# A change to a kernel

A Trainium2 kernel in Tile for eight cores. Each change is traced through the code before it is run; then its result is given, and at the end why.

## The inputs

From the reference program:

~~~python
kernel_name = 'mk_vit_tower_postln_d1_tok_img256_r4_fcc871'
~~~

The reference program's inputs, by name, type and shape, before any split over the cores:

~~~text
x: bfloat16 [8, 64, 128, 64]
L0_tok_W: bfloat16 [64, 1152]
L0_attn_Q: bfloat16 [8, 64, 64]
L0_attn_E: bfloat16 [8, 64, 64]
L0_ffn_Wr: bfloat16 [64, 8]
L0_ffn_br: bfloat16 [8]
L0_ffn_W1: bfloat16 [8, 64, 64]
L0_ffn_b1: bfloat16 [8, 64]
L0_ffn_g1: bfloat16 [8, 64]
L0_ffn_be1: bfloat16 [8, 64]
L0_ffn_m1: bfloat16 [8, 64]
L0_ffn_v1: bfloat16 [8, 64]
L0_ffn_W2: bfloat16 [8, 64, 64]
L0_ffn_b2: bfloat16 [8, 64]
L0_ffn_g2: bfloat16 [8, 64]
L0_ffn_be2: bfloat16 [8, 64]
L0_ffn_m2: bfloat16 [8, 64]
L0_ffn_v2: bfloat16 [8, 64]
L0_ffn_Wo: bfloat16 [8, 64, 64]
L0_ffn_bo: bfloat16 [8, 64]
~~~

## The kernel

This version passes the check below.

~~~python
import ml_dtypes
import numpy as np
from concourse import bass, mybir
from concourse.libnrt import PhysicalAddress, get_dma_mask_from_physical, logical_to_physical_core_id
BF = mybir.dt.bfloat16
F32 = mybir.dt.float32
AF = mybir.ActivationFunctionType
OP = mybir.AluOpType
ET = mybir.EngineType
AX = mybir.AxisListType
NARM = 512
LN_EPS = 1e-5
BN_EPS = 1e-3
def input_shard_spec():
    return {"x": (None, None, None, ("core_a", "core_b", "hbm"))}
def _consts():
    eye = np.eye(128)
    e64 = np.eye(64)
    half = np.arange(128) // 64
    same = (half[:, None] == half[None, :]).astype(np.float64)
    cen64 = e64 - 1.0 / 64
    f = np.concatenate([np.arange(9), np.arange(9)])
    p = np.arange(16)
    ang = 2 * np.pi * f[:, None] * p[None, :] / 16
    dft = np.where(np.arange(18)[:, None] < 9, np.cos(ang), -np.sin(ang)) / 4
    d4 = np.zeros((128, 64))
    for ob in range(4):
        d4[ob * 18 : ob * 18 + 18, ob * 16 : ob * 16 + 16] = dft
    ii = np.concatenate([e64, e64], axis=0)
    c1 = np.concatenate([d4, ii, ii, eye], axis=1)
    u = np.arange(128) % 64
    mask = (u[:, None] <= np.arange(64)[None, :]).astype(np.float64)
    em = np.zeros((128, 4, 8))
    for g in range(4):
        em[:64, g, 2 * g] = 1
        em[64:, g, 2 * g + 1] = 1
    cc = np.concatenate([cen64, cen64], 0)
    c2 = np.concatenate([mask, cc / 2, same / 64, cc, em.reshape(128, 32), np.ones((128, 128))], axis=1)
    mi = np.zeros((8, 128, 8, 128))
    for pid in range(8):
        mi[pid, :, :pid, :] = np.concatenate([ii, ii], 1)[:, None, :]
    b = lambda a: np.ascontiguousarray(a.astype(ml_dtypes.bfloat16))
    return b(c1), b(c2), b(mi.reshape(8, 128, 1024))
def kernel(tc, ins, outs):
    nc = tc.nc
    out = outs[0]
    G = [list(range(8))]
    c1_np, c2_np, mi_np = _consts()
    c1_d = nc.inline_tensor(c1_np, name="c_one")
    c2_d = nc.inline_tensor(c2_np, name="c_two")
    mi_d = nc.inline_tensor(mi_np, name="c_mi")
    with (
        tc.sbuf_pool(name="sb", bufs=1) as sb,
        tc.psum_pool(name="ps", bufs=8) as pp,
        tc.manual_schedule(engines={ET.PE, ET.DVE, ET.Activation, ET.SP}),
    ):
        cnt = [0]
        def T(shape, dt=BF, name=None):
            return sb.tile(shape, dt, name=name)
        def P(shape=(128, 512), dt=F32):
            cnt[0] += 1
            return pp.tile(list(shape), dt, name=f"ps{cnt[0]}", tag="ps")
        def mm(o, lhsT, rhs, start=True, stop=True, skip=True):
            return nc.tensor.matmul(o, lhsT=lhsT, rhs=rhs, start=start, stop=stop, skip_group_check=skip)
        def flat(ap):
            n = len(ap.shape) - 1
            names = " ".join("abcdef"[:n])
            return ap.rearrange(f"p {names} -> p ({names})")
        v, s, gps = nc.vector, nc.scalar, nc.gpsimd
        D, A = v.tensor_copy, s.copy
        H = [slice(0, 64), slice(64, 128)]
        w16 = T([72, 16, 64], name="w16")
        W = ins["L0_tok_W"].rearrange("(oo ob) (k c) -> (ob k) oo c", ob=4, k=18)
        xs = T([128, 4, 136, 8], name="xs")
        xin = ins["x"].rearrange("(b h) c t v -> b (h c) (t v)", h=2)
        c1 = T([128, 320], name="c1")
        qd = T([128, 8, 64], name="qd")
        q_in = ins["L0_attn_Q"].rearrange("h i j -> i h j")
        e_n = T([64, 8, 64], name="e_n")
        c2 = T([128, 480], name="c2")
        mi = T([128, 8, 128], name="mi")
        w1r = T([128, 8, 64], name="w1r")
        w1_in = ins["L0_ffn_W1"].rearrange("e d h -> d e h")
        w2b = T([128, 4, 128], name="w2b")
        w2_in = ins["L0_ffn_W2"].rearrange("(g e) h k -> e h g k", e=2)
        wo = T([128, 4, 64], name="wo")
        wr = T([128, 8], name="wr")
        br = T([1, 8], name="br")
        bo = T([8, 64], name="bo")
        vec = T([40, 128], name="vec")
        xl = lambda eng, b4: eng.dma_start(out=flat(xs[:, b4, 0:128, :]), in_=xin[b4])
        nc.sync.dma_start(out=w16[:, 0:8, :], in_=W[:, 0:8])
        s.dma_start(out=w16[:, 8:16, :], in_=W[:, 8:16])
        nc.sync.dma_start(out=c1[:], in_=c1_d[:, :])
        xl(s, 0)
        xl(nc.sync, 1)
        xl(s, 2)
        xl(nc.sync, 3)
        s.preload_act_table_set("natural_log_exp_and_others")
        nc.sync.dma_start(out=qd[H[0]], in_=q_in)
        nc.sync.dma_start(out=qd[H[1]], in_=q_in)
        nc.sync.dma_start(out=c2[:], in_=c2_d[:, :])
        pid = nc.sync.partition_id()
        nc.sync.dma_start(out=mi[:].rearrange("p r m -> p (r m)"), in_=mi_d[bass.ds(pid, 1), :, :].rearrange("o p r -> (o p) r"))
        nc.sync.dma_start(out=e_n[:], in_=ins["L0_attn_E"].rearrange("h i j -> i h j"))
        d4, dup, ident = c1[0:72, 0:64], c1[:, 64:192], c1[:, 192:320]
        mask, cen_h, ones, cen2 = c2[:, 0:64], c2[:, 64:128], c2[:, 128:256], c2[:, 256:320]
        emask = c2[:, 320:352].rearrange("p (g e) -> p g e", g=4)
        onesf = c2[:, 352:480]
        names = ["b1", "g1", "be1", "m1", "v1", "b2", "g2", "be2", "m2", "v2"]
        for i, n in enumerate(names):
            (gps if i < 6 else nc.sync).dma_start(out=vec[4 * i : 4 * i + 4, :], in_=ins["L0_ffn_" + n].rearrange("(g e) h -> g (e h)", g=4))
        evs = [T([128, 8, 256], name=f"ev2_{hf}") for hf in range(2)]
        warm = T([128, 512], name="warm")
        v.memset(warm[:], 0.0)
        eps_ln = T([128, 1], F32, name="eps_ln")
        v.memset(eps_ln[:], LN_EPS)
        eps_bn = T([128, 1], F32, name="eps_bn")
        v.memset(eps_bn[:], BN_EPS)
        v.memset(w2b[:], 0.0)
        g0b = T([128, 2, 4, 2, 128], name="g0b")
        v.memset(g0b[:], 0.0)
        for e in evs:
            v.memset(e[:], 0.0)
        nc.sync.dma_start(out=w1r[H[0]], in_=w1_in)
        nc.sync.dma_start(out=w1r[H[1]], in_=w1_in)
        nc.sync.dma_start(out=w2b[H[0], :, 0:64], in_=w2_in[0])
        nc.sync.dma_start(out=w2b[H[1], :, 64:128], in_=w2_in[1])
        nc.sync.dma_start(out=wo[:], in_=ins["L0_ffn_Wo"].rearrange("(g e) k d -> (e k) g d", e=2))
        nc.sync.dma_start(out=wr[H[0], :], in_=ins["L0_ffn_Wr"][:, :])
        nc.sync.dma_start(out=wr[H[1], :], in_=ins["L0_ffn_Wr"][:, :])
        nc.sync.dma_start(out=br[:], in_=ins["L0_ffn_br"].rearrange("(o e) -> o e", o=1))
        nc.sync.dma_start(out=bo[:], in_=ins["L0_ffn_bo"][:, :])
        def warmup(n, cols=512):
            wps = P()
            for _ in range(n):
                mm(wps[:, 0:cols], warm[:, 0:128], warm[:, 0:cols])
        warmup(6)
        wt2 = T([128, 16, 16, 4], name="wt2")
        for ib in range(2):
            wp = P((128, 8, 64))
            for o in range(8):
                for d in range(2):
                    mm(wp[H[d], o, :], w16[:, ib * 8 + o, :], d4)
            (D if ib == 0 else A)(wt2[:, :, ib * 8 : ib * 8 + 8, :], wp[:].rearrange("c oo (ob p) -> c p oo ob", ob=4))
        warmup(1)
        warmup(1, 256)
        z = T([128, 2, 2, 128], name="z")
        sn = T([128, 4, 2, 64], name="sn")
        st2 = T([128, 2, 4, 128], name="st2")
        def conv(bp):
            for par in range(2):
                b4 = 2 * bp + par
                gps.tensor_copy(xs[:, b4, 128:136, :], xs[:, b4, 127:128, :].to_broadcast([128, 8, 8]))
            zt = [P((128, 128)) for _ in range(2)]
            for p in range(16):
                for par in range(2):
                    for hf in range(2):
                        mm(zt[hf][H[par], :], flat(wt2[H[hf], p]), xs[H[hf], 2 * bp + par, p : p + 121 : 8, :].rearrange("p n v -> p v n"), start=p == 0, stop=p == 15)
            return zt
        def zevac(bp, zt):
            D(z[:, 0, bp, :], zt[0][:])
            A(z[:, 1, bp, :], zt[1][:])
        def dups(bp):
            dp = [P((128, 2, 128)) for _ in range(2)]
            for par in range(2):
                mm(dp[par][:], dup[H[par], :], z[H[par], :, bp, :])
            return dp
        def dups_evac(bp, dp):
            for par in range(2):
                (D if par == 0 else A)(st2[:, :, 2 * bp + par, :], dp[par][:])
        def tokens(bp):
            sp = P((128, 2, 2, 64))
            for hf in range(2):
                mm(sp[:, hf], z[:, hf, bp, :], ident, start=hf == 0)
            return sp
        def tokens_evac(bp, sp):
            D(sn[:, 2 * bp : 2 * bp + 2].rearrange("p a h i -> p h a i"), sp[:])
        qs = T([128, 4, 2, 512], name="qs")
        def queries(bp, hq):
            qp = [P((128, 2, 256)) for _ in range(2)]
            for k in range(2):
                for hf in range(2):
                    hp = 2 * hq + k
                    mm(qp[hf][:, k], flat(qd[H[hf], 2 * hp : 2 * hp + 2, :]), flat(st2[H[hf], hf, 2 * bp : 2 * bp + 2, :]), start=k == 0)
            return qp
        def queries_evac(bp, hq, qp, engs):
            for hf in range(2):
                engs[hf](qs[:, 2 * hq : 2 * hq + 2, hf, bp * 256 : bp * 256 + 256], qp[hf][:])
        at = T([128, 2, 2, 2, 512], name="at")
        def scores(hf, bp):
            ab = [P((128, 2, 4, 64)) for _ in range(2)]
            for bb in range(2):
                for sub in range(2):
                    b4 = bp * 2 + bb
                    c0 = b4 * 128 + sub * 64
                    for h2 in range(2):
                        mm(ab[h2][H[sub], bb], st2[H[h2], hf, b4, sub * 64 : sub * 64 + 64], qs[H[h2], :, hf, c0 : c0 + 64], start=bb == 0)
            return ab
        def scores_evac(hf, bp, ab, pool):
            for h2 in range(2):
                dst = at[:, hf, bp, h2, :].rearrange("p (x t) -> p x t", t=64)
                mk = mask.unsqueeze(1).to_broadcast([128, 8, 64])
                if h2 == 1 and pool:
                    raw = T([128, 512], name=f"raw{hf}{bp}")
                    A(raw[:], flat(ab[h2][:]))
                    gps.tensor_tensor(dst, raw[:].rearrange("p (x t) -> p x t", t=64), mk, OP.mult)
                else:
                    v.tensor_tensor(dst, ab[h2][:].rearrange("p b h t -> p (b h) t"), mk, OP.mult)
        zt = conv(0)
        zevac(0, zt)
        warmup(1)
        dp = dups(0)
        dups_evac(0, dp)
        zt = conv(1)
        sp0 = tokens(0)
        q0 = queries(0, 0)
        zevac(1, zt)
        tokens_evac(0, sp0)
        q1 = queries(0, 1)
        queries_evac(0, 0, q0, (A, D))
        dp = dups(1)
        sp = tokens(1)
        vec_t = P((128, 40))
        mm(vec_t[:], vec[:], ident[0:40, 0:40])
        tokens_evac(1, sp)
        dups_evac(1, dp)
        warmup(1)
        gp = P((128, 4, 64))
        for b4 in range(4):
            for hf in range(2):
                mm(gp[H[hf], b4, :], sn[:, b4, hf, :], sn[:, b4, hf, :], start=b4 == 0)
        gc = T([128, 256], name="gc")
        D(gc[:], flat(gp[:]))
        vt = T([128, 10, 4], F32, name="vt")
        A(flat(vt[:]), vec_t[:])
        queries_evac(0, 1, q1, (A, A))
        sv = T([128, 2, 4], F32, name="sv")
        tv_ = T([128, 2, 4], F32, name="tv_")
        v5 = vt[:].rearrange("p (l k) g -> p l k g", l=2)
        s.activation(sv[:], v5[:, :, 4, :], AF.Ln, bias=eps_bn[:])
        every = T([128, 8, 256], name="every")
        with tc.collective(replica_groups=G, shared_outs=[every[:]], sems=1, stream="gram") as cc:
            (recv,) = cc.sems
            cc.remote_dma_broadcast_einops(every[:], gc[:], remote_sem=recv, repeat="R p f -> S p R f")
            cc.wait_inc(recv, 16, acquire=[every[:]])
        ab = scores(0, 0)
        q0 = queries(1, 0)
        scores_evac(0, 0, ab, True)
        s.activation(sv[:], sv[:], AF.Exp, scale=-0.5)
        queries_evac(1, 0, q0, (A, A))
        ab = scores(1, 0)
        q1 = queries(1, 1)
        gs = P((128, 4, 2, 64))
        for b4 in range(4):
            for hf in range(2):
                for h2 in range(2):
                    mm(gs[H[h2], b4, hf], sn[0:64, b4, hf, :], sn[0:64, b4, hf, :], start=b4 == 0 and hf == 0)
        scores_evac(1, 0, ab, False)
        wom = T([128, 4], F32, name="wom")
        v.tensor_reduce(wom[:], wo[:], AX.X, OP.add)
        bom = T([8, 1], F32, name="bom")
        v.tensor_reduce(bom[:], bo[:], AX.X, OP.add)
        v.tensor_scalar_mul(bom[:], bom[:], -1.0 / 64)
        queries_evac(1, 1, q1, (A, A))
        pf = [P((128, 4, 64)) for _ in range(2)]
        for r in range(8):
            for hf in range(2):
                mm(flat(pf[hf][:]), mi[H[hf], r, :], every[H[hf], r, :], start=r == 0, stop=r == 7)
        og = T([128, 4, 2, 64], name="og")
        A(flat(og[:]), flat(gs[:]))
        def g0_evac(hf, sub):
            for h2 in range(2):
                dst = g0b[H[h2], sub, :, hf, h2 * 64 : h2 * 64 + 64]
                if sub == 0:
                    A(dst, pf[hf][H[h2]])
                else:
                    v.tensor_tensor(dst, pf[hf][H[h2]], og[H[h2], :, hf, :], OP.add)
        ab = scores(0, 1)
        ep = P((128, 4, 64))
        for hp in range(4):
            for h2 in range(2):
                mm(ep[H[h2], hp], e_n[:, 2 * hp + h2, :], cen2[0:64, :], start=hp == 0)
        epair = T([128, 4, 64], name="epair")
        g0_evac(0, 0)
        g0_evac(1, 1)
        g0_evac(1, 0)
        g0_evac(0, 1)
        scores_evac(0, 1, ab, False)
        A(epair[:], ep[:])
        sd = T([128, 2, 4, 128], name="sd")
        gps.tensor_mul(sv[:], sv[:], v5[:, :, 1, :])
        for l in range(2):
            gps.tensor_tensor(sd[:, l], ident.unsqueeze(1).to_broadcast([128, 4, 128]), sv[:, l, :].unsqueeze(2).to_broadcast([128, 4, 128]), OP.mult)
        gps.tensor_sub(tv_[:], v5[:, :, 0, :], v5[:, :, 3, :])
        gps.tensor_mul(tv_[:], tv_[:], sv[:])
        gps.tensor_add(tv_[:], tv_[:], v5[:, :, 2, :])
        nt2 = T([128, 4], F32, name="nt2")
        gps.tensor_scalar_mul(nt2[:], tv_[:, 1, :], -1.0)
        t2b = T([128, 4, 8], name="t2b")
        gps.tensor_tensor(t2b[:], emask, tv_[:, 1, :].unsqueeze(2).to_broadcast([128, 4, 8]), OP.mult)
        gps.tensor_scalar_mul(wom[:], wom[:], 1.0 / 64)
        woc = T([128, 4, 64], name="woc")
        gps.tensor_tensor(woc[:], wo[:], wom[:].unsqueeze(2).to_broadcast([128, 4, 64]), OP.subtract)
        wr8 = T([128, 8], name="wr8")
        s.mul(wr8[:], wr[:], 0.125)
        w2s = T([128, 4, 128], name="w2s")
        w1s = T([128, 8, 64], name="w1s")
        cvec = T([8, 2, 64], name="cvec")
        def ffn_params_a(l):
            w, wr_ = ((w1s, w1r), (w2s, w2b))[l]
            sp_ = P()
            mm(sp_[:], onesf, flat(sd[:, l]))
            v.tensor_tensor(flat(w[:]), sp_[:], flat(wr_[:]), OP.mult)
        def ffn_params_c():
            cv = P((8, 2, 64))
            for hf in range(2):
                gs_ = (0, 1) if hf == 0 else (0, 1, 3)
                for g in gs_:
                    mm(cv[:, hf], t2b[:, g, :], woc[:, g, :], start=hf == 0 and g == 0, stop=g == gs_[-1])
            for hf in range(2):
                v.scalar_tensor_tensor(cvec[:, hf], bo[:], bom[:], cv[:, hf], OP.add, OP.add)
        bt = T([128, 4, 2, 512], name="bt")
        h1 = T([128, 512], name="h1")
        def b_local(bp, hf):
            bk = [P((128, 2, 4, 64)) for _ in range(2)]
            for bb in range(2):
                for sub in range(2):
                    for h2 in range(2):
                        mm(bk[sub][H[h2], bb], sn[H[sub], bp * 2 + bb, hf, :], at[H[sub], hf, bp, h2, bb * 256 : bb * 256 + 256], start=bb == 0, stop=False)
            return bk
        def b_prefix(bp, hf, bk):
            for sub in range(2):
                for bb in range(2):
                    b4 = bp * 2 + bb
                    c0 = b4 * 128 + sub * 64
                    mm(bk[sub][:, bb], g0b[:, sub, b4, hf, :], qs[:, :, hf, c0 : c0 + 64], start=False)
        def b_evac(bp, hf, bk):
            for sub in range(2):
                dst = bt[:, :, hf, :].rearrange("p hp (b sb t) -> p sb b hp t", sb=2, b=4)[:, sub, bp * 2 : bp * 2 + 2]
                (A if sub == 0 else D)(dst, bk[sub][:])
        b0 = b_local(0, 0)
        b1 = b_local(0, 1)
        b_prefix(0, 0, b0)
        ab = scores(1, 1)
        b_evac(0, 0, b0)
        b_prefix(0, 1, b1)
        scores_evac(1, 1, ab, True)
        b_evac(0, 1, b1)
        b0 = b_local(1, 0)
        b_prefix(1, 0, b0)
        b1 = b_local(1, 1)
        def yproj(bp):
            c0 = bp * 256
            yp = P((128, 256))
            for hf in range(2):
                mm(yp[H[hf], :], cen_h, flat(st2[:, hf, bp * 2 : bp * 2 + 2, :]), start=True, stop=False)
            for hp in range(4):
                for hf in range(2):
                    mm(yp[H[hf], :], epair[:, hp, :], bt[:, hp, hf, c0 : c0 + 256], start=False, stop=hp == 3)
            return yp
        lnt = [[T([128, 256], dt, name=f"{n}{bp}") for n, dt in (("sq", BF), ("lv", F32), ("rs", F32))] for bp in range(2)]
        def ln_a(bp, yp):
            sq, lv, rs = lnt[bp]
            s.activation(sq[:], yp[:], AF.Square)
        def ln_m(bp):
            sq, lv, rs = lnt[bp]
            vp1 = P((128, 256))
            mm(vp1[:], ones, sq[:])
            return vp1
        def ln_b(bp, yp, vp1):
            sq, lv, rs = lnt[bp]
            s.activation(lv[:], vp1[:], AF.Ln, bias=eps_ln[:])
            s.activation(rs[:], lv[:], AF.Exp, scale=-0.5)
            v.tensor_tensor(h1[:, bp * 256 : bp * 256 + 256], yp[:], rs[:], OP.mult)
        b_evac(1, 0, b0)
        b_prefix(1, 1, b1)
        b_evac(1, 1, b1)
        y0 = yproj(0)
        ln_a(0, y0)
        y1 = yproj(1)
        vp0 = ln_m(0)
        ln_a(1, y1)
        vp1 = ln_m(1)
        ffn_params_a(0)
        warmup(4)
        ln_b(0, y0, vp0)
        ln_b(1, y1, vp1)
        a1 = T([128, 2, 4, 512], name="a1")
        h2t = T([128, 2, 4, 512], name="h2t")
        def layer1(g, hf, eng):
            zp = P()
            mm(zp[:], flat(w1s[H[hf], 2 * g : 2 * g + 2, :]), h1[H[hf], :])
            def evac():
                b1 = tv_[:, 0, g : g + 1]
                if eng is A:
                    s.activation(a1[:, hf, g, :], zp[:], AF.Relu, bias=b1)
                else:
                    v.tensor_scalar(a1[:, hf, g, :], zp[:], b1, 0.0, OP.add, OP.max)
            return evac
        def layer2(g, hf):
            zp = P()
            mm(zp[:], w2s[:, g, :], a1[:, hf, g, :])
            return zp
        t4 = lambda ap: ap.rearrange("p (b t) -> p b t", b=4)
        wb = lambda g: wbc[:, g, :].unsqueeze(1).to_broadcast([128, 4, 128])
        h2r = T([128, 2, 2, 512], name="h2r")
        def l2_relu(g, hf, zp):
            s.activation(h2r[:, hf, g - 2, :], zp[:], AF.Relu, bias=tv_[:, 1, g : g + 1])
        def l2_mul(g, hf, eng=v):
            eng.tensor_tensor(t4(h2t[:, hf, g, :]), t4(h2r[:, hf, g - 2, :]), wb(g), OP.mult)
        def l2_max(g, hf, zp):
            v.scalar_tensor_tensor(t4(h2t[:, hf, g, :]), t4(zp[:]), nt2[:, g : g + 1], wb(g), OP.max, OP.mult)
        def oproj(hf):
            ph = H[hf]
            yp = P((128, 256))
            for l in range(4):
                mm(yp[:, l * 64 : l * 64 + 64], flat(wtl[:, l]), cvec[:, hf], start=l == 0, stop=False)
            for l in range(4):
                mm(yp[:, l * 64 : l * 64 + 64], h1[ph, :].rearrange("p (m l) -> p l m", l=4)[:, l, :], cen2[ph, :], start=False, stop=False)
            go = (1, 0, 2, 3) if hf == 0 else (0, 1, 3, 2)
            for g in go:
                for l in range(4):
                    mm(yp[:, l * 64 : l * 64 + 64], h2t[:, hf, g, :].rearrange("p (m l) -> p l m", l=4)[:, l, :], woc[:, g, :], start=False, stop=g == go[3])
            return yp
        t64 = lambda ap: ap.rearrange("p (l d) -> p l d", l=4)
        l2t = [(T([128, 256], F32, name=f"sq2_{hf}"), T([128, 4], F32, name=f"vs{hf}"), T([128, 4], F32, name=f"rs2_{hf}"), T([128, 256], name=f"o{hf}")) for hf in range(2)]
        def ln2_a(hf, yp):
            sq, vs, rs, o = l2t[hf]
            s.activation(sq[:], yp[:], AF.Square)
            v.tensor_reduce(vs[:], t64(sq[:]), AX.X, OP.add)
        def ln2_b(hf, yp):
            sq, vs, rs, o = l2t[hf]
            s.activation(vs[:], vs[:], AF.Ln, bias=eps_ln[:], scale=1.0 / 64)
            s.activation(rs[:], vs[:], AF.Exp, scale=-0.5)
            v.tensor_tensor(t64(o[:]), t64(yp[:]), rs[:].unsqueeze(2).to_broadcast([128, 4, 64]), OP.mult)
        gathered = []
        def phys(arm, rank):
            base = arm.logical - arm.logical % 8
            return logical_to_physical_core_id(base + rank, arm.node_id_4, trn_type="TRN2")
        def gather(hf):
            ev2 = evs[hf]
            o = l2t[hf][3]
            with tc.collective(replica_groups=G, shared_outs=[ev2[:]], sems=1, stream=f"out{hf}") as cc:
                (recv,) = cc.sems
                for arm in tc.SwitchCoreId([ET.Pool], n=NARM):
                    r = arm.logical % 8
                    dst = phys(arm, 0)
                    pa = PhysicalAddress.from_phys(dst, node_id=arm.node_id_4)
                    cc.remote_dma(
                        ev2[:, r, :],
                        o[:],
                        remote_sem=recv,
                        pid=pa.pnc,
                        routing_id=pa.rid,
                        dma_engine_mask=get_dma_mask_from_physical(arm.pa.phys, dst),
                    )
                    if r == 0:
                        total = sum(bin(get_dma_mask_from_physical(phys(arm, k), dst)).count("1") for k in range(8))
                        cc.wait_inc(recv, total, acquire=[ev2[:]])
            gathered.append(ev2)
        lg = P((128, 8))
        mm(lg[:], onesf[0:1, :], br[:], start=True, stop=False)
        for b4 in range(4):
            mm(lg[:], h1[:, b4 * 128 : b4 * 128 + 128], wr8[:], start=False, stop=b4 == 3)
        e20 = layer1(2, 0, D)
        e30 = layer1(3, 0, A)
        e10 = layer1(1, 0, A)
        e00 = layer1(0, 0, D)
        nmx = T([128, 1], F32, name="nmx")
        v.tensor_reduce(nmx[:], lg[:], AX.X, OP.max, negate=True)
        ex = T([128, 8], F32, name="ex")
        es = T([128, 1], F32, name="es")
        s.activation(ex[:], lg[:], AF.Exp, bias=nmx[:], accum_out=es[:])
        e20()
        e30()
        e10()
        ri = T([128, 1], F32, name="ri")
        v.reciprocal(ri[:], es[:])
        ffn_params_a(1)
        wx = T([128, 8, 64], name="wx")
        v.tensor_scalar(wx[:], ex[:].unsqueeze(2).to_broadcast([128, 8, 64]), ri[:], None, OP.mult)
        z20 = layer2(2, 0)
        l2_relu(2, 0, z20)
        z30 = layer2(3, 0)
        l2_relu(3, 0, z30)
        wbp = P((128, 4, 128))
        for g in range(4):
            mm(wbp[:, g, :], flat(wx[:, 2 * g : 2 * g + 2, :]), ident, start=g == 0)
        wtp = P((8, 128))
        mm(wtp[:], wx[:, :, 0], ident)
        e00()
        z10 = layer2(1, 0)
        z00 = layer2(0, 0)
        wbc = T([128, 4, 128], name="wbc")
        D(wbc[:], wbp[:])
        wt = T([8, 128], name="wt")
        wtl = T([8, 4, 4, 32], name="wtl")
        A(wt[:], wtp[:])
        gps.tensor_copy(wtl[:], wt[:].rearrange("e (t l) -> e l t", l=4).unsqueeze(2).to_broadcast([8, 4, 4, 32]))
        l2_mul(2, 0, gps)
        l2_mul(3, 0, gps)
        e01 = layer1(0, 1, A)
        e11 = layer1(1, 1, A)
        e21 = layer1(2, 1, A)
        l2_max(1, 0, z10)
        e01()
        l2_max(0, 0, z00)
        e11()
        e31 = layer1(3, 1, A)
        e21()
        z01 = layer2(0, 1)
        e31()
        l2_max(0, 1, z01)
        z11 = layer2(1, 1)
        l2_max(1, 1, z11)
        ffn_params_c()
        z21 = layer2(2, 1)
        l2_relu(2, 1, z21)
        z31 = layer2(3, 1)
        l2_max(3, 1, z31)
        l2_mul(2, 1)
        yo0 = oproj(0)
        ln2_a(0, yo0)
        ln2_b(0, yo0)
        gather(0)
        yo1 = oproj(1)
        ln2_a(1, yo1)
        ln2_b(1, yo1)
        gather(1)
        ov = out.rearrange("(b f) (r th l) d -> f b th r (l d)", f=2, r=8, l=4)
        for hf in range(2):
            for b in range(4):
                (nc.sync if hf == 0 or b % 2 == 0 else s).dma_start(out=ov[hf, b], in_=gathered[hf][b * 32 : b * 32 + 32, :, :])
~~~

## The check

Each version is built for the chip and then run in the instruction-level simulator with its race detector on. The run must end, and the outputs must be finite and agree with the reference within bounds. A version can fail by a data race, a semaphore race, a deadlock, NaN or inf, wrong values, a read of memory that it has not written, or a refusal by the build. The simulator fills memory that was never written with NaN and refuses most reads of bytes that still belong to an earlier tile. Tile gives a tile its slot at its first write; tiles of one tag take their slots in the order in which the code first writes them, while other ready work may be reordered; a deadlock over slots is found when the kernel is built.

## Change 1, to the kernel above

~~~diff
--- before.py
+++ after.py
@@ -87,7 +87,7 @@
         wr = T([128, 8], name="wr")
         br = T([1, 8], name="br")
         bo = T([8, 64], name="bo")
-        vec = T([40, 128], name="vec")
+        vec = T([8, 5, 128], name="vec")
         xl = lambda eng, b4: eng.dma_start(out=flat(xs[:, b4, 0:128, :]), in_=xin[b4])
         nc.sync.dma_start(out=w16[:, 0:8, :], in_=W[:, 0:8])
         s.dma_start(out=w16[:, 8:16, :], in_=W[:, 8:16])
@@ -109,7 +109,7 @@
         onesf = c2[:, 352:480]
         names = ["b1", "g1", "be1", "m1", "v1", "b2", "g2", "be2", "m2", "v2"]
         for i, n in enumerate(names):
-            (gps if i < 6 else nc.sync).dma_start(out=vec[4 * i : 4 * i + 4, :], in_=ins["L0_ffn_" + n].rearrange("(g e) h -> g (e h)", g=4))
+            (gps if i < 6 else nc.sync).dma_start(out=vec[i // 5 * 4 : i // 5 * 4 + 4, i % 5, :], in_=ins["L0_ffn_" + n].rearrange("(g e) h -> g (e h)", g=4))
         evs = [T([128, 8, 256], name=f"ev2_{hf}") for hf in range(2)]
         warm = T([128, 512], name="warm")
         v.memset(warm[:], 0.0)
@@ -118,8 +118,7 @@
         eps_bn = T([128, 1], F32, name="eps_bn")
         v.memset(eps_bn[:], BN_EPS)
         v.memset(w2b[:], 0.0)
-        g0b = T([128, 2, 4, 2, 128], name="g0b")
-        v.memset(g0b[:], 0.0)
+        g0s = T([128, 2, 2, 4, 64], name="g0s")
         for e in evs:
             v.memset(e[:], 0.0)
         nc.sync.dma_start(out=w1r[H[0]], in_=w1_in)
@@ -209,6 +208,12 @@
                     v.tensor_tensor(dst, ab[h2][:].rearrange("p b h t -> p (b h) t"), mk, OP.mult)
         zt = conv(0)
         zevac(0, zt)
+        rsv = T([8, 128], F32, name="rsv")
+        srow = T([8, 128], name="srow")
+        trow = T([8, 128], name="trow")
+        tmp8 = T([8, 128], F32, name="tmp8")
+        tv_ = T([128, 2, 4], F32, name="tv_")
+        nt2 = T([128, 4], F32, name="nt2")
         warmup(1)
         dp = dups(0)
         dups_evac(0, dp)
@@ -221,8 +226,6 @@
         queries_evac(0, 0, q0, (A, D))
         dp = dups(1)
         sp = tokens(1)
-        vec_t = P((128, 40))
-        mm(vec_t[:], vec[:], ident[0:40, 0:40])
         tokens_evac(1, sp)
         dups_evac(1, dp)
         warmup(1)
@@ -232,76 +235,60 @@
                 mm(gp[H[hf], b4, :], sn[:, b4, hf, :], sn[:, b4, hf, :], start=b4 == 0)
         gc = T([128, 256], name="gc")
         D(gc[:], flat(gp[:]))
-        vt = T([128, 10, 4], F32, name="vt")
-        A(flat(vt[:]), vec_t[:])
-        queries_evac(0, 1, q1, (A, A))
-        sv = T([128, 2, 4], F32, name="sv")
-        tv_ = T([128, 2, 4], F32, name="tv_")
-        v5 = vt[:].rearrange("p (l k) g -> p l k g", l=2)
-        s.activation(sv[:], v5[:, :, 4, :], AF.Ln, bias=eps_bn[:])
+        s.activation(rsv[:], vec[:, 4, :], AF.Ln, bias=eps_bn[0:8])
+        A(qs[:, 2:4, 0, 0:256], q1[0][:])
+        s.activation(rsv[:], rsv[:], AF.Exp, scale=-0.5)
+        A(qs[:, 2:4, 1, 0:256], q1[1][:])
         every = T([128, 8, 256], name="every")
         with tc.collective(replica_groups=G, shared_outs=[every[:]], sems=1, stream="gram") as cc:
             (recv,) = cc.sems
             cc.remote_dma_broadcast_einops(every[:], gc[:], remote_sem=recv, repeat="R p f -> S p R f")
             cc.wait_inc(recv, 16, acquire=[every[:]])
-        ab = scores(0, 0)
         q0 = queries(1, 0)
-        scores_evac(0, 0, ab, True)
-        s.activation(sv[:], sv[:], AF.Exp, scale=-0.5)
-        queries_evac(1, 0, q0, (A, A))
-        ab = scores(1, 0)
         q1 = queries(1, 1)
-        gs = P((128, 4, 2, 64))
-        for b4 in range(4):
-            for hf in range(2):
+        ab00 = scores(0, 0)
+        ab10 = scores(1, 0)
+        queries_evac(1, 0, q0, (D, A))
+        queries_evac(1, 1, q1, (D, A))
+        scores_evac(0, 0, ab00, True)
+        ab01 = scores(0, 1)
+        scores_evac(1, 0, ab10, True)
+        ab11 = scores(1, 1)
+        scores_evac(0, 1, ab01, True)
+        gs = P((128, 2, 4, 64))
+        for hf in range(2):
+            for b4 in range(4):
                 for h2 in range(2):
-                    mm(gs[H[h2], b4, hf], sn[0:64, b4, hf, :], sn[0:64, b4, hf, :], start=b4 == 0 and hf == 0)
-        scores_evac(1, 0, ab, False)
+                    mm(gs[H[h2], hf, b4], sn[0:64, b4, hf, :], sn[0:64, b4, hf, :], start=b4 == 0 and hf == 0)
+        og = T([128, 2, 256], name="og")
+        A(flat(og[:]), flat(gs[:]))
+        scores_evac(1, 1, ab11, True)
+        pf = [P((128, 4, 64)) for _ in range(2)]
+        for r in range(8):
+            for hf in range(2):
+                mm(flat(pf[hf][:]), mi[H[hf], r, :], every[H[hf], r, :], start=r == 0, stop=r == 7)
+        ep = P((128, 4, 64))
+        for hp in range(4):
+            for h2 in range(2):
+                mm(ep[H[h2], hp], e_n[:, 2 * hp + h2, :], cen2[0:64, :], start=hp == 0)
+        epair = T([128, 4, 64], name="epair")
+        for hf in range(2):
+            A(flat(g0s[:, 0, hf]), flat(pf[hf][:]))
+            v.tensor_tensor(flat(g0s[:, 1, 1 - hf]), flat(pf[1 - hf][:]), og[:, 1 - hf, :], OP.add)
+        A(epair[:], ep[:])
+        gps.tensor_tensor(srow[:], rsv[:], vec[:, 1, :], OP.mult)
+        gps.tensor_tensor(tmp8[:], vec[:, 0, :], vec[:, 3, :], OP.subtract)
+        gps.tensor_tensor(tmp8[:], tmp8[:], srow[:], OP.mult)
+        gps.tensor_tensor(trow[:], tmp8[:], vec[:, 2, :], OP.add)
         wom = T([128, 4], F32, name="wom")
         v.tensor_reduce(wom[:], wo[:], AX.X, OP.add)
         bom = T([8, 1], F32, name="bom")
         v.tensor_reduce(bom[:], bo[:], AX.X, OP.add)
         v.tensor_scalar_mul(bom[:], bom[:], -1.0 / 64)
-        queries_evac(1, 1, q1, (A, A))
-        pf = [P((128, 4, 64)) for _ in range(2)]
-        for r in range(8):
-            for hf in range(2):
-                mm(flat(pf[hf][:]), mi[H[hf], r, :], every[H[hf], r, :], start=r == 0, stop=r == 7)
-        og = T([128, 4, 2, 64], name="og")
-        A(flat(og[:]), flat(gs[:]))
-        def g0_evac(hf, sub):
-            for h2 in range(2):
-                dst = g0b[H[h2], sub, :, hf, h2 * 64 : h2 * 64 + 64]
-                if sub == 0:
-                    A(dst, pf[hf][H[h2]])
-                else:
-                    v.tensor_tensor(dst, pf[hf][H[h2]], og[H[h2], :, hf, :], OP.add)
-        ab = scores(0, 1)
-        ep = P((128, 4, 64))
-        for hp in range(4):
-            for h2 in range(2):
-                mm(ep[H[h2], hp], e_n[:, 2 * hp + h2, :], cen2[0:64, :], start=hp == 0)
-        epair = T([128, 4, 64], name="epair")
-        g0_evac(0, 0)
-        g0_evac(1, 1)
-        g0_evac(1, 0)
-        g0_evac(0, 1)
-        scores_evac(0, 1, ab, False)
-        A(epair[:], ep[:])
-        sd = T([128, 2, 4, 128], name="sd")
-        gps.tensor_mul(sv[:], sv[:], v5[:, :, 1, :])
-        for l in range(2):
-            gps.tensor_tensor(sd[:, l], ident.unsqueeze(1).to_broadcast([128, 4, 128]), sv[:, l, :].unsqueeze(2).to_broadcast([128, 4, 128]), OP.mult)
-        gps.tensor_sub(tv_[:], v5[:, :, 0, :], v5[:, :, 3, :])
-        gps.tensor_mul(tv_[:], tv_[:], sv[:])
-        gps.tensor_add(tv_[:], tv_[:], v5[:, :, 2, :])
-        nt2 = T([128, 4], F32, name="nt2")
-        gps.tensor_scalar_mul(nt2[:], tv_[:, 1, :], -1.0)
-        t2b = T([128, 4, 8], name="t2b")
-        gps.tensor_tensor(t2b[:], emask, tv_[:, 1, :].unsqueeze(2).to_broadcast([128, 4, 8]), OP.mult)
         gps.tensor_scalar_mul(wom[:], wom[:], 1.0 / 64)
         woc = T([128, 4, 64], name="woc")
         gps.tensor_tensor(woc[:], wo[:], wom[:].unsqueeze(2).to_broadcast([128, 4, 64]), OP.subtract)
+        t2b = T([128, 4, 8], name="t2b")
         wr8 = T([128, 8], name="wr8")
         s.mul(wr8[:], wr[:], 0.125)
         w2s = T([128, 4, 128], name="w2s")
@@ -310,8 +297,15 @@
         def ffn_params_a(l):
             w, wr_ = ((w1s, w1r), (w2s, w2b))[l]
             sp_ = P()
-            mm(sp_[:], onesf, flat(sd[:, l]))
+            for g in range(4):
+                mm(sp_[:, g * 128 : g * 128 + 128], ident[0:8, l * 4 + g : l * 4 + g + 1].to_broadcast([8, 128]), srow[:], start=g == 0)
             v.tensor_tensor(flat(w[:]), sp_[:], flat(wr_[:]), OP.mult)
+        def ffn_params_t():
+            tp = P((128, 8))
+            mm(tp[:], trow[:], ident[0:8, 0:8])
+            A(flat(tv_[:]), tp[:])
+            gps.tensor_scalar_mul(nt2[:], tv_[:, 1, :], -1.0)
+            gps.tensor_tensor(t2b[:], emask, tv_[:, 1, :].unsqueeze(2).to_broadcast([128, 4, 8]), OP.mult)
         def ffn_params_c():
             cv = P((8, 2, 64))
             for hf in range(2):
@@ -334,7 +328,8 @@
                 for bb in range(2):
                     b4 = bp * 2 + bb
                     c0 = b4 * 128 + sub * 64
-                    mm(bk[sub][:, bb], g0b[:, sub, b4, hf, :], qs[:, :, hf, c0 : c0 + 64], start=False)
+                    for h2 in range(2):
+                        mm(bk[sub][H[h2], bb], g0s[H[h2], sub, hf, b4, :], qs[H[h2], :, hf, c0 : c0 + 64], start=False)
         def b_evac(bp, hf, bk):
             for sub in range(2):
                 dst = bt[:, :, hf, :].rearrange("p hp (b sb t) -> p sb b hp t", sb=2, b=4)[:, sub, bp * 2 : bp * 2 + 2]
@@ -342,14 +337,16 @@
         b0 = b_local(0, 0)
         b1 = b_local(0, 1)
         b_prefix(0, 0, b0)
-        ab = scores(1, 1)
         b_evac(0, 0, b0)
+        b2 = b_local(1, 0)
         b_prefix(0, 1, b1)
-        scores_evac(1, 1, ab, True)
         b_evac(0, 1, b1)
-        b0 = b_local(1, 0)
-        b_prefix(1, 0, b0)
-        b1 = b_local(1, 1)
+        b_prefix(1, 0, b2)
+        b_evac(1, 0, b2)
+        b3 = b_local(1, 1)
+        b_prefix(1, 1, b3)
+        b_evac(1, 1, b3)
+        ffn_params_t()
         def yproj(bp):
             c0 = bp * 256
             yp = P((128, 256))
@@ -373,17 +370,15 @@
             s.activation(lv[:], vp1[:], AF.Ln, bias=eps_ln[:])
             s.activation(rs[:], lv[:], AF.Exp, scale=-0.5)
             v.tensor_tensor(h1[:, bp * 256 : bp * 256 + 256], yp[:], rs[:], OP.mult)
-        b_evac(1, 0, b0)
-        b_prefix(1, 1, b1)
-        b_evac(1, 1, b1)
         y0 = yproj(0)
         ln_a(0, y0)
+        ffn_params_a(0)
         y1 = yproj(1)
         vp0 = ln_m(0)
         ln_a(1, y1)
+        ffn_params_a(1)
         vp1 = ln_m(1)
-        ffn_params_a(0)
-        warmup(4)
+        ffn_params_c()
         ln_b(0, y0, vp0)
         ln_b(1, y1, vp1)
         a1 = T([128, 2, 4, 512], name="a1")
@@ -477,7 +472,6 @@
         e10()
         ri = T([128, 1], F32, name="ri")
         v.reciprocal(ri[:], es[:])
-        ffn_params_a(1)
         wx = T([128, 8, 64], name="wx")
         v.tensor_scalar(wx[:], ex[:].unsqueeze(2).to_broadcast([128, 8, 64]), ri[:], None, OP.mult)
         z20 = layer2(2, 0)
@@ -514,7 +508,6 @@
         l2_max(0, 1, z01)
         z11 = layer2(1, 1)
         l2_max(1, 1, z11)
-        ffn_params_c()
         z21 = layer2(2, 1)
         l2_relu(2, 1, z21)
         z31 = layer2(3, 1)
~~~

### Trace

1. Hunks in order.
- `vec` becomes [8,5,128]; its ten DMAs target `vec[i // 5 * 4 : ..., i % 5, :]`.
- `g0b` and its memset go; `g0s` [128,2,2,4,64] comes.
- `rsv`, `srow`, `trow`, `tmp8` are new; `tv_`, `nt2` are declared earlier.
- The `vec_t` transpose, `vt`, `sv`, `sd` go.
- `scores`/`queries` are reordered; every `scores_evac` uses the Pool path.
- `gs`/`og` are relaid as (hf, b4); `pf` goes to `g0s` in four copies.
- `ffn_params_a` selects rows of `srow`; `ffn_params_t` is new.
- `b_prefix` splits into two 64-row matmuls; the `b_*` calls are reordered.
- `ffn_params_a(1)` and `ffn_params_c` move earlier; `warmup(4)` goes.

2. Is `vec` fully written before use? i=0 writes rows 0:4, column block 0; i=4 rows 0:4, block 4; i=5 rows 4:8, block 0; i=9 rows 4:8, block 4. All 8×5 blocks are covered, each a [4,128] destination from a "(g e) h -> g (e h)" source of [4,128]. `vec[:, 4, :]` is v1 in rows 0-3 and v2 in rows 4-7, as `names` says. `eps_bn[0:8]` supplies the matching bias, set by its memset.

3. Is the batch-norm arithmetic the same? `rsv = exp(-0.5 ln(v+eps))`; `srow = rsv*vec[:,1]` is gamma over deviation; `tmp8 = (vec0 - vec3)*srow`; `trow = tmp8 + vec[:,2]`. The old code formed (b-m)*sv+be. `srow` and `trow` round to bf16. The scale was already bf16 in `sd`; the shift gains a rounding of about 2^-9 relative, small beside the bf16 activations it joins. All operands sit on partitions 0-7, inside one Pool core, and none is PSUM, so the Pool access rule is kept.

4. Row selection: `ident[0:8, l * 4 + g : l * 4 + g + 1].to_broadcast([8, 128])` as lhsT gives out[m,n] = sum_p ident[p,k] srow[p,n] = srow[k,n]. For l=0,g=0, k=0; l=0,g=3, k=3; l=1,g=3, k=7, which is the second layer's last group. Four outputs of 128 fp32 columns fill one 2 KiB bank. `start=g == 0` clears the bank's bits once, and later groups overwrite disjoint columns where bits are clear. The stationary step of 0 lies inside the step range the Trainium skill's TensorE page gives for fast weight load. The result multiplies `flat(w1r)`, whose columns are (2g+e)*64+h, matching g*128+(e h).

5. `ffn_params_t`: trow [8,128] against ident[0:8,0:8] yields [128,8], column l*4+g, copied into `flat(tv_[:])` of (2,4). `nt2` and `t2b` follow on Pool from `tv_`. `ffn_params_c` reads `t2b` and `woc` on PE afterwards, and both are produced by earlier lines. First readers of `tv_` as bias are in `layer1`, later. Closed.

6. PSUM slots, eight of one tag. After `gc` and the `q1` copies: queries(1,0) 2, queries(1,1) 2, scores(0,0) 2, scores(1,0) 2, a total of 8. The next tile, `ab01`, follows both `queries_evac` calls and `scores_evac(0,0)` in the text, so its slots come from consumers that are earlier on DVE and ACT. The Pool path frees the bank at `A(raw[:], ...)`, not at the Pool multiply. Middle: `gs` 1, `ab11` 2, `pf` 2, `ep` 1, `b0` 2 makes 8; `b1` waits on `A(flat(og[:]), ...)`, which is earlier. End: tp, y0, sp_, y1, vp0, sp_, vp1, cv makes 8; `lg` waits for tp's ACT copy. Does any consumer need a later PE tile? `cvec` needs cv, and `ln_b`'s multiplies come after it on DVE and need y0, vp0, both already issued. No cycle.

7. Are scores(0,1) and scores(1,1) fed? They read qs columns 256:512, written by `queries_evac(1,0)` and `(1,1)`, both printed earlier. scores(0,0) reads columns 0:256: hq=0 from `queries_evac(0, 0, q0, (A, D))`, hq=1 from `A(qs[:, 2:4, 0, 0:256], q1[0][:])`. Raw tiles have four distinct names. Complete.

8. `g0s` without a memset: hf=0 writes [0,0] by ACT and [1,1] by DVE; hf=1 writes [0,1] and [1,0]. All four (sub,hf) planes are filled over 128 partitions. `pf[hf]` is duplicated in both halves because `mi` rows are [ii,ii]. `og[:, 1 - hf, :]` is [128,256] with b4 outer, matching `gs[H[h2], hf, b4]`. For `gs`, the first matmul in each half starts, before any other in that half. ACT and DVE swap `pf` banks on the second trip; Tile serializes any same-bank pair of two engines, so those reads are ordered.

9. `b_prefix` math: g0b was block-diagonal, so out[H[h2]] = g^T qs[H[h2]]; the new pair computes exactly that. The accumulate bits were set by `b_local`, whose start at bb=0 precedes bb=1 in each half; nothing clears them later.

10. But does the pair put different row tiles into one bank? For sub=0, bb=0: h2=0 uses rows 0-63 and writes `bk[0]` partitions 0-63; h2=1 uses rows 64-127 and writes `bk[0]` partitions 64-127. Different row tiles, one bank, different quadrants. The Trainium skill's PSUM page quotes AWS that different row tiles cannot access one bank at the same time, while its measured error is for one bank × quadrant. This pair has disjoint quadrants.

11. Same quadrant: `b_local(1,1)` ends L1 (rows 0, b3[0] low), L2 (rows 0, b3[0] high), L3 (rows 1, b3[1] low), L4 (rows 1, b3[1] high). Prefix P1 is (rows 0, b3[0] low), P2 is (rows 1, b3[0] high). P2 accumulates onto L2's quadrant from another row tile. P2 uses the same 64×64 array tile as L4, so it streams behind L4; the TensorE page states matmuls start and end in program order, so L2 ends no later than L4. The mirror case: P5 (rows 0, b3[1] low) follows L3, with P1 to P4 between. For b0, eight matmuls of b1 intervene; for b2, b1's prefix follows its evacuation of b0 and the eight prefix matmuls intervene. So the write order holds, though no semaphore states it, and the margin at b3 is thin. This remains an open risk rather than a shown overlap.

12. `oproj(1)` in the unchanged text goes from `wtl` on rows 0-7 to `h1[ph, :]` on rows 64-127 in one bank, but with different row-tile sizes, so it does not settle step 11.

13. Weighing: values, first writes, slots and operands all close. The riskiest new access is P2 in `b_prefix(1, 1, b3)`, closed as far as it can be by in-order matmul completion and by L4 occupying the same tile. If anything fails, a PSUM conflict across row tiles there is the first candidate. The forecast is that the version passes, with that reservation.

Verdict before the run: it passes the check (chance of passing: 62 in 100).

### Result

The version failed with a data race.

~~~text
concourse.bass_interp.WorkerRaceCondition: Worker process crashed during simulation: 1 (exit code 1), 2 (exit code 1), 3 (exit code 1), 4 (exit code 1), 5 (exit code 1), 6 (exit code 1), 7 (exit code 1), 8 (exit code 1)
Worker 1 raised bass_rust.PsumBankConflict: PSUM bank conflict (core 0): PE WRITE(ps39_564) and the earlier PE WRITE(ps39_564) both use PSUM bank 7, partitions 64-95, and nothing orders them: the earlier instruction is PE instruction #560 and engine PE is only synchronized with PE instructions through #530. PSUM collision: two Tensor Engine matmuls from different row tiles (stationary operands at SBUF partitions 0 and 64, tiling mode 64x64) write the same PSUM bank quadrant (partitions 64-127 and 64-127) without ordering. The PE array runs different row tiles of one tiling mode concurrently; o [cut]
Prior Instruction I-571 :  PE Matmult out=[dt.float32@ps39_564_set+33024:[[512, 64], [1, 256]]] in=[dt.bfloat16@at_214_set+768:[[4096, 64], [1, 256]], dt.bfloat16@sn_211_set+128:[[512, 64], [1, 64]]] start_tensor_calc=False stop_tensor_calc=False tile_size=(64, 64) tile_position=(0, 64) ldweights=False  layer=timed_kernel
Current Instruction I-585 :  PE Matmult out=[dt.float32@ps39_564_set+32768:[[512, 64], [1, 256]]] in=[dt.bfloat16@qs_213_set+262144:[[4096, 64], [1024, 4], [1, 64]], dt.bfloat16@g0s_150_set+65536:[[1024, 64], [1, 64]]] start_tensor_calc=False stop_tensor_calc=True tile_size=(64, 64) tile_position=(64, 64) ldweights=False  layer=timed_kernel
Prior Instruction Traceback:
File "kernel.py", line 337, in kernel
b0 = b_local(0, 0)
File "kernel.py", line 324, in b_local
mm(bk[sub][H[h2], bb], sn[H[sub], bp * 2 + bb, hf, :], at[H[sub], hf, bp, h2, bb * 256 : bb * 256 + 256], start=bb == 0, stop=False)
File "kernel.py", line 64, in mm
~~~

## Trying a fix

Both writes go to ps39 (`b0[0]`), partitions 64-127. I-571 is `b_local(0, 0)` at sub=0, bb=1, h2=1: `sn` offset 128 on row 0, column 256. I-585 is `b_prefix(0, 0, b0)` at bb=0, h2=1: `g0s` and `qs` on row 64, column 0. The columns differ, the bank quadrant does not. Step 11 saw this pairing, but trusted program order and the `b1` matmuls between; queue order does not order row tiles of one tiling mode. The split prefix set it off. Its mirror, sub=1 with h2=0, and all four `b_prefix` calls share the slip. A repair needs a prefix spanning all 128 rows, as before: a block-diagonal stationary with zeroed off-diagonal blocks. Moving the calls would leave the unordered pair; separate banks would add slots and a sum.

~~~diff
--- before.py
+++ after.py
@@ -119,5 +119,6 @@
         v.memset(eps_bn[:], BN_EPS)
         v.memset(w2b[:], 0.0)
-        g0s = T([128, 2, 2, 4, 64], name="g0s")
+        g0s = T([128, 2, 2, 4, 128], name="g0s")
+        v.memset(g0s[:], 0.0)
         for e in evs:
             v.memset(e[:], 0.0)
@@ -274,6 +275,7 @@
         epair = T([128, 4, 64], name="epair")
         for hf in range(2):
-            A(flat(g0s[:, 0, hf]), flat(pf[hf][:]))
-            v.tensor_tensor(flat(g0s[:, 1, 1 - hf]), flat(pf[1 - hf][:]), og[:, 1 - hf, :], OP.add)
+            for h2 in range(2):
+                A(g0s[H[h2], 0, hf, :, h2 * 64 : h2 * 64 + 64], pf[hf][H[h2]])
+                v.tensor_tensor(g0s[H[h2], 1, 1 - hf, :, h2 * 64 : h2 * 64 + 64], pf[1 - hf][H[h2]], og[H[h2], 1 - hf, :].rearrange("p (b i) -> p b i", b=4), OP.add)
         A(epair[:], ep[:])
         gps.tensor_tensor(srow[:], rsv[:], vec[:, 1, :], OP.mult)
@@ -329,6 +331,5 @@
                     b4 = bp * 2 + bb
                     c0 = b4 * 128 + sub * 64
-                    for h2 in range(2):
-                        mm(bk[sub][H[h2], bb], g0s[H[h2], sub, hf, b4, :], qs[H[h2], :, hf, c0 : c0 + 64], start=False)
+                    mm(bk[sub][:, bb], g0s[:, sub, hf, b4, :], qs[:, :, hf, c0 : c0 + 64], start=False)
         def b_evac(bp, hf, bk):
             for sub in range(2):
~~~

Each prefix is again one 128-row matmul over the 64-row locals, the pattern the passing kernel ran clean. Zeroed off-diagonal blocks keep the product the same. `g0s` takes 4096 bytes per partition, as `g0b` did, and the PSUM tiles and their order stay. Evacuations double to eight half-height copies in the same engine order. What remains is a fault later than I-585 in the reordered `ffn_params` calls, or the bf16 shift; neither looks wrong on recount. Chance of passing: 87 in 100.

The patched version passed the check.

The pass confirms that removing the second 64-row tile from each bank is enough. It is a cure, though not run on a chip. It gives up the memset-free `g0s`, the split prefix and the full-height evacuations; the rest of the change stays. "A repair needs a prefix spanning all 128 rows" is too strong: the prefix halves in PSUM tiles of their own, one row tile each, summed afterwards, would also do.

## Why change 1 failed

The rule that decides it is on the Trainium skill's PSUM page and in the message: two different row tiles of one tiling mode may not write one bank × quadrant unordered. Between two PE matmuls that write one tile Tile adds nothing beyond queue order.

Before the change, `b_local` kept row tile `H[sub]` to `bk[sub]`, and the prefix used all 128 rows of `g0b`, so no second row tile of the 64×64 mode reached the bank.

On a chip the collision is measured (error 1004, or wrong sums). Whether this pair, separated by other matmuls, really overlaps is unclear and not run.

The trace in hindsight. Step 11 went wrong, and step 13 rested on it. Step 11 found the right kind of pair ("P2 accumulates onto L2's quadrant from another row tile"), then left it as an open risk, weighed by "matmuls start and end in program order".

In-order completion was taken as the ordering. The text quoted in step 10 leaves the synchronization of row tiles to software. Matmuls in between are not a wait, so `b0`, thought safer than `b3`, is the site reported.

No wait on the earlier matmul stands between the two; `b_evac` comes only afterwards. Two smaller slips did no harm. Step 3 counts one new rounding of the shift, but `tmp8` is also multiplied by `srow`, which is already bf16. Step 6 names one release for `b1`, which has two tiles and so needs two slots. Step 10 was correct about P1 against P2, and the patched version's pass bears out the slot order, operands and values that it kept.

To carry over. When a matmul is split over its rows and its parts write a PSUM tile that other matmuls write too, list the row tile of every matmul writing each bank × quadrant. Two different row tiles of one tiling mode there need a wait or an explicit drain between them, and queue order or intervening matmuls do not count.
